# A change to a kernel

A Trainium2 kernel in raw Bass. Each change is traced through the code before it is run; then its result is given, and at the end why.

## The inputs

From the reference program:

~~~python
kernel_name = 'mk_rec_standalone_d1_rec_r8_d6fe87'
~~~

The reference program's inputs, by name, type and shape:

~~~text
r_dense_inputs: float32 [2048, 8]
r_sparse_inputs: int32 [2048, 3]
r_seq_inputs: int32 [2048, 40, 2]
r_item_inputs: int32 [2048, 2]
L0_rec_emb_sparse: float32 [3, 12500, 64]
L0_rec_emb_seq: float32 [2, 12500, 64]
L0_rec_att_W1: float32 [512, 80]
L0_rec_att_b1: float32 [80]
L0_rec_att_W2: float32 [80, 40]
L0_rec_att_b2: float32 [40]
L0_rec_att_Wf: float32 [40, 1]
L0_rec_att_bf: float32 [1]
L0_rec_bn_gamma: float32 [456]
L0_rec_bn_beta: float32 [456]
L0_rec_bn_mean: float32 [456]
L0_rec_bn_var: float32 [456]
L0_rec_ffn_W1: float32 [456, 80]
L0_rec_ffn_b1: float32 [80]
L0_rec_ffn_a1: float32 [80]
L0_rec_ffn_W2: float32 [80, 40]
L0_rec_ffn_b2: float32 [40]
L0_rec_ffn_a2: float32 [40]
L0_rec_out_W: float32 [40, 1]
L0_rec_out_b: float32 [1]
~~~

## The kernel

This version passes the check below. Parts that the changes do not touch are left out, as marked.

~~~python
from contextlib import ExitStack
import concourse.bass as bass
from concourse import mybir
F32 = mybir.dt.float32
I32 = mybir.dt.int32
ALU = mybir.AluOpType
ACT = mybir.ActivationFunctionType
AX = mybir.AxisListType
P = 128
MASKED = -2.0 ** 32 + 1
BN_EPS = 0.001
def build(nc, dense, sparse, seq, item, emb_sparse, emb_seq, att_w1, att_b1, att_w2, att_b2, att_wf, att_bf,
          bn_gamma, bn_beta, bn_mean, bn_var, ffn_w1, ffn_b1, ffn_a1, ffn_w2, ffn_b2, ffn_a2, out_w, out_b, identity, out):
    ROWS, L, NB = seq.shape
    V, E = emb_seq.shape[1:]
    NS, ND = sparse.shape[1], dense.shape[1]
    D = NB * E
    A1, A2 = att_w2.shape
    H1, H2 = ffn_w2.shape
    TILES = ROWS // P
    PAIRS = TILES // 2
    G = 4
    GROUPS = L // G
    N = G * P
    SEQ, NX = L * NB, L * NB + NB
    W = 2 * P
    EARLY = 7
    UP = 64
    assert D == P and A2 <= UP and TILES % 2 == 0 and GROUPS % 2 == 0 and EARLY == 7 and GROUPS == 10
    seq_table = emb_seq.rearrange("n v e -> (n v) e")
    sparse_table = emb_sparse.rearrange("n v e -> (n v) e")
    USER, ITEM, DENSE = (0, D), (D, D), (2 * D, ND)
    SPARSE_A, SPARSE_B = (2 * D + ND, 2 * E), (2 * D + ND + 2 * E, (NS - 2) * E)
    CHUNKS = [USER, ITEM, DENSE, SPARSE_A, SPARSE_B]
    ctx = ExitStack()
    with ctx:
        def sb(name, shape, dt=F32):
            return ctx.enter_context(nc.sbuf_tensor(name, shape, dt))
        def ps(name):
            return ctx.enter_context(nc.psum_tensor(name, [P, 512], F32))
        def sem(name):
            return ctx.enter_context(nc.semaphore(name))
        raw = sb("raw", [P, TILES + 1, NX], I32)
# ... lines 44 to 49 left out
        masked = [sb(f"masked{h}", [P, L], I32) for h in range(2)]
        masked_logit = sb("masked_logit", [P, L])
        hist = sb("hist", [P, 2, L * D])
        items = sb("items", [P, 2, D])
        sparse_rows = sb("sparse_rows", [P, TILES, NS * E])
        dense_rows = sb("dense_rows", [P, TILES, ND])
        dense_now = sb("dense_now", [P, ND])
        ident = sb("ident", [P, P])
# ... lines 58 to 66 left out
        fw1 = sb("fw1", [P, len(CHUNKS), H1])
        fb1 = sb("fb1", [H1, 1])
# ... lines 69 to 72 left out
        ow = sb("ow", [H2, 1])
        ob = sb("ob", [1, 1])
# ... lines 75 to 80 left out
        hist_t = sb("hist_t", [P, 2, N])
        prod_t = sb("prod_t", [P, 2, N])
        hidden1 = sb("hidden1", [A1, 2, N])
        hidden2 = sb("hidden2", [P, N // 2])
        item_t = sb("item_t", [P, P])
        item_part = sb("item_part", [A1, P])
        logit = sb("logit", [P, L])
# ... lines 88 to 93 left out
        rescale = sb("rescale", [P, 1])
        total = sb("total", [P, 1])
        inv_total = sb("inv_total", [P, 1])
        early_sum = sb("early_sum", [P, D])
        odd_sum = sb("odd_sum", [P, D])
        user = sb("user", [P, D])
        x = sb("x", [P, 3, P])
        part = sb("part", [H1, ROWS])
        x_sparse = sb("x_sparse", [P, 2, W])
        z1 = sb("z1", [H1, W])
        n1 = sb("n1", [H1, W])
        y1 = sb("y1", [H1, W])
        z2 = sb("z2", [H2, W])
        n2 = sb("n2", [H2, W])
        y2 = sb("y2", [H2, W])
        score = sb("score", [1, ROWS])
        turned = [ps(f"turned{s}") for s in range(2)]
        pre1 = [ps(f"pre1{s}") for s in range(2)]
        pre2 = ps("pre2")
        logits = ps("logits")
        small = ps("small")
        sums = ps("sums")
        even_acc, odd_acc = sums[:, 0:D], sums[:, D:2 * D]
        idx_loaded = sem("idx_loaded")
        idx_rest_loaded = sem("idx_rest_loaded")
        att_weights_loaded = sem("att_weights_loaded")
# ... lines 120 to 123 left out
        ident_ready = sem("ident_ready")
# ... lines 125 to 130 left out
        items_landed = [sem(f"items_landed{h}") for h in range(2)]
        sparse_landed = [sem(f"sparse_landed{p}") for p in range(PAIRS)]
        group_landed = [sem(f"group_landed{s}") for s in range(2)]
        last_landed = [sem(f"last_landed{h}") for h in range(2)]
        group_ready = sem("group_ready")
        tile_consumed = sem("tile_consumed")
        group_turned = sem("group_turned")
        group_copied = sem("group_copied")
# ... lines 139 to 141 left out
        hidden1_ready = sem("hidden1_ready")
# ... lines 143 to 157 left out
        sum_step = sem("sum_step")
        user_step = sem("user_step")
        user_ready = sem("user_ready")
        sparse_idx_step = sem("sparse_idx_step")
        sparse_idx_ready = sem("sparse_idx_ready")
        sparse_turned = sem("sparse_turned")
        sparse_copied = sem("sparse_copied")
        part_done = sem("part_done")
        part_ready = sem("part_ready")
        user_turned = sem("user_turned")
        user_copied = sem("user_copied")
# ... lines 169 to 175 left out
        score_done = sem("score_done")
        score_ready = sem("score_ready")
        def wait(eng, semaphore, count):
            eng.wait_ge(semaphore, count)
            eng.nop(nofuse=True)
        block = ctx.enter_context(nc.Block())
        @block.sync
        def _(sp):
# ... lines 184 to 186 left out
            with nc.allow_non_contiguous_dma(reason="short index rows and vectors by partition"):
# ... lines 188 to 209 left out
                for tile, vector in ((fb1, ffn_b1), (fa1, ffn_a1), (fb2, ffn_b2), (fa2, ffn_a2), (ob, out_b)):
                    sp.dma_start(tile[:, :], vector.rearrange("(p o) -> p o", o=1)).then_inc(ffn_weights_loaded, 16)
                sp.dma_start(fw2[:, :], ffn_w2).then_inc(ffn_weights_loaded, 16)
                sp.dma_start(ow[:, :], out_w).then_inc(ffn_weights_loaded, 16)
            sp.wait_ge(score_ready, PAIRS)
            sp.dma_start(out.rearrange("r o -> o r"), score[:, :]).then_inc(stored, 16)
            sp.wait_ge(stored, 16)
        ATT_LOADS = 16 * 8
        FFN_LOADS = 16 * (1 + 5 * len(CHUNKS) + 7)
        @block.gpsimd
        def _(gp):
            def gather(rows, table, index, landed):
                gp.indirect_dma_start(rows, None, table, bass.IndirectOffsetOnAxis(ap=index, axis=0)).then_inc(landed, 16)
            with gp.Fori(0, PAIRS) as pair:
                for half in range(2):
                    tile = pair * 2 + half
                    wait(gp, idx_ready, tile + 1)
                    wait(gp, tile_consumed, tile + 1)
                    for n in range(NB):
                        gather(items[:, half, n * E:(n + 1) * E], seq_table, idx[half][:, SEQ + n:SEQ + n + 1],
                               items_landed[half])
                    for g in range(GROUPS):
                        landed = last_landed[half] if g == GROUPS - 1 else group_landed[g % 2]
                        for k in range(G * NB):
                            if g > 0 and k == 6:
                                used = (GROUPS - (g - 1) % 2) // 2
                                gp.wait_ge(group_landed[(g - 1) % 2], 16 * G * NB * (tile * used + (g - 1) // 2 + 1))
                                gp.nop(nofuse=True).then_inc(group_ready, 1)
                            c = g * G * NB + k
                            gather(hist[:, half, c * E:(c + 1) * E], seq_table, idx[half][:, c:c + 1], landed)
            gp.wait_ge(sparse_idx_ready, 1)
            for tile in range(TILES):
                for n in range(NS):
                    gather(sparse_rows[:, tile, n * E:(n + 1) * E], sparse_table, idx_sparse[:, tile, n:n + 1],
                           sparse_landed[tile // 2])
        @block.tensor
        def _(pe):
            pe.sem_inc(tile_consumed, 2)
            pe.wait_ge(ident_ready, 16)
            pe.wait_ge(att_weights_loaded, ATT_LOADS)
            pe.wait_ge(w1_ready, 1)
            with pe.Fori(0, PAIRS) as pair:
                for half in range(2):
                    tile = pair * 2 + half
                    base = tile * GROUPS
                    def turn_group(g):
                        if g < GROUPS - 1:
                            pe.wait_ge(group_ready, tile * (GROUPS - 1) + (g + 1))
                        else:
                            pe.wait_ge(last_landed[half], 16 * G * NB * (pair + 1))
                        for j in range(G):
                            step = g * G + j
                            last = nc.tensor.transpose(turned[g % 2][:, j * P:(j + 1) * P],
                                                       hist[:, half, step * D:(step + 1) * D], ident[:, :])
                        last.then_inc(group_turned, 1)
                    def layer1(g):
                        pe.wait_ge(group_copied, base + (g + 1))
                        nc.tensor.matmul(pre1[g % 2][0:A1, :], w1_hist[:, :], hist_t[:, g % 2, :], start=True, stop=False)
                        pe.wait_ge(product_ready, base + (g + 1))
                        nc.tensor.matmul(pre1[g % 2][0:A1, :], w1_prod, prod_t[:, g % 2, :], start=False, stop=True)\
                            .then_inc(layer1_done, 1)
                    def layer2(g):
                        pe.wait_ge(hidden1_ready, base + (g + 1))
                        for k in range(2):
                            last = nc.tensor.matmul(pre2[UP * k:UP * (k + 1), 0:N // 2], w2[:, :],
                                                    hidden1[:, g % 2, k * N // 2:(k + 1) * N // 2], start=True, stop=True)
                        last.then_inc(layer2_done, 1)
                    def logits_of(g):
                        pe.wait_ge(hidden2_ready, base + (g + 1))
                        for j in range(2):
                            last = nc.tensor.matmul(logits[:, g * G + 2 * j:g * G + 2 * j + 2],
                                                    hidden2[:, j * P:(j + 1) * P], wf[:, :], start=True, stop=True)
                        return last
# ... lines 283 to 285 left out
                    nc.tensor.transpose(small[0:ND, 2 * P:3 * P], dense_now[:, :], ident[:, :]).then_inc(item_turned, 1)
                    pe.wait_ge(item_copied, tile + 1)
                    nc.tensor.matmul(small[0:A1, P:2 * P], w1_item[:, :], item_t[:, :], start=True, stop=True)\
                        .then_inc(item_part_done, 1)
                    turn_group(0)
                    for g in range(EARLY):
                        if g + 1 < EARLY:
                            turn_group(g + 1)
                        layer1(g)
                        if g >= 2:
                            logits_of(g - 2)
                        if g >= 1:
                            layer2(g - 1)
                    logits_of(EARLY - 2)
                    layer2(EARLY - 1)
                    logits_of(EARLY - 1).then_inc(early_logits_done, 1)
                    turn_group(EARLY)
                    layer1(EARLY)
                    layer2(EARLY)
                    logits_of(EARLY)
                    turn_group(EARLY + 1)
                    layer1(EARLY + 1)
                    turn_group(EARLY + 2)
                    layer1(EARLY + 2)
                    layer2(EARLY + 1)
                    logits_of(EARLY + 1)
                    layer2(EARLY + 2)
                    logits_of(EARLY + 2).then_inc(logits_done, 1)
                    pe.wait_ge(item_part_ready, tile + 1)
                    pe.wait_ge(user_ready, tile + 1)
                    nc.tensor.transpose(small[:, 3 * P:4 * P], user[:, :], ident[:, :]).then_inc(user_turned, 1)
                    for c in (1, 2, 0):
                        if c == 0:
                            pe.wait_ge(user_copied, tile + 1)
                            pe.sem_inc(tile_consumed, 1)
                        k = CHUNKS[c][1]
                        last = nc.tensor.matmul(logits[0:H1, P:2 * P], fw1[0:k, c, :], x[0:k, c, :], start=(c == 1),
                                                stop=(c == 0))
                    last.then_inc(part_done, 1)
                    pe.wait_ge(part_ready, tile + 1)
            def turn_sparse(p):
                pe.wait_ge(sparse_landed[p], 2 * 16 * NS)
                for h in range(2):
                    rows = sparse_rows[:, 2 * p + h, :]
                    nc.tensor.transpose(turned[0][:, h * P:(h + 1) * P], rows[:, 0:2 * E], ident[:, :])
                    last = nc.tensor.transpose(turned[0][0:SPARSE_B[1], W + h * P:W + (h + 1) * P], rows[:, 2 * E:NS * E],
                                               ident[:, :])
                last.then_inc(sparse_turned, 1)
# ... lines 334 to 341 left out
            def output(p):
                pe.wait_ge(y2_ready, p + 1)
                if p > 0:
                    pe.wait_ge(score_ready, p)
                nc.tensor.matmul(logits[0:1, 0:W], ow[:, :], y2[:, :], start=True, stop=True).then_inc(score_done, 1)
            for p in range(PAIRS):
                turn_sparse(p)
                if p > 0:
# ... lines 350 to 354 left out
            output(PAIRS - 1)
        @block.scalar
        def _(act):
            act.wait_ge(ffn_weights_loaded, FFN_LOADS)
            act.wait_ge(padded, 1)
            nc.scalar.activation(std[:, :], bn[:, 3, :], ACT.Sqrt, bias=eps[:, :]).then_inc(std_ready, 1)
            act.wait_ge(bn_ready, 1)
            def normalised(to, c, region):
                k = CHUNKS[c][1]
                return nc.scalar.activation(to, region, ACT.Identity, scale=bn_scale[0:k, c:c + 1],
                                            bias=bn_shift[0:k, c:c + 1])
            with act.Fori(0, PAIRS) as pair:
                for half in range(2):
                    tile = pair * 2 + half
                    base = tile * GROUPS
                    def copy_group(g, slot):
                        act.wait_ge(group_turned, base + (g + 1))
                        nc.scalar.copy(hist_t[:, slot, :], turned[slot][:, :]).then_inc(group_copied, 1)
                    def sigmoid1(g, slot):
                        act.wait_ge(item_added, base + (g + 1))
                        nc.scalar.activation(hidden1[:, slot, :], pre1[slot][0:A1, :], ACT.Sigmoid).then_inc(hidden1_ready, 1)
                    def sigmoid2(g):
                        act.wait_ge(layer2_done, base + (g + 1))
                        nc.scalar.activation(hidden2[:, :], pre2[:, 0:N // 2], ACT.Sigmoid, bias=b2[:, :])\
                            .then_inc(hidden2_ready, 1)
# ... lines 380 to 388 left out
                    sigmoid1(0, 0)
                    copy_group(2, 0)
                    sigmoid1(1, 1)
                    with act.Fori(0, (EARLY - 3) // 2) as step:
                        for s in range(2):
                            g = step * 2 + (2 + s)
                            sigmoid2(g - 2)
                            copy_group(g + 1, 1 - s)
                            sigmoid1(g, s)
                    sigmoid2(EARLY - 3)
                    sigmoid1(EARLY - 1, 0)
                    sigmoid2(EARLY - 2)
# ... lines 401 to 411 left out
                    copy_group(EARLY + 2, 1)
                    sigmoid2(EARLY + 1)
                    sigmoid1(EARLY + 2, 1)
                    sigmoid2(EARLY + 2)
                    act.preload_act_table(ACT.Exp)
                    act.wait_ge(max_ready, tile + 1)
                    nc.scalar.activation(rescale[:, :], neg_max_early[:, :], ACT.Exp, bias=neg_max[:, :], scale=-1.0)
                    nc.scalar.activation(weight[:, EARLY * G:L], logit[:, EARLY * G:L], ACT.Exp, bias=neg_max[:, :],
                                         accum_out=total_late[:, :]).then_inc(weights_ready, 1)
                    act.preload_act_table(ACT.Sigmoid)
                    act.wait_ge(user_turned, tile + 1)
                    normalised(x[:, 0, :], 0, small[:, 3 * P:4 * P]).then_inc(user_copied, 1)
                    wait(act, part_done, tile + 1)
                    nc.scalar.activation(part[:, bass.ds(tile * P, P)], logits[0:H1, P:2 * P], ACT.Identity, bias=fb1[:, :])\
                        .then_inc(part_ready, 1)
            def copy_sparse(p):
                act.wait_ge(sparse_turned, p + 1)
                k = SPARSE_B[1]
                normalised(x_sparse[:, 0, :], 3, turned[0][:, 0:W])
                normalised(x_sparse[0:k, 1, :], 4, turned[0][0:k, W:2 * W]).then_inc(sparse_copied, 1)
            def add_bias2(p):
                act.wait_ge(ffn2_done, p + 1)
                nc.scalar.activation(z2[:, :], pre2[0:H2, 0:W], ACT.Identity, bias=fb2[:, :]).then_inc(z2_ready, 1)
            def score_of(p):
                wait(act, score_done, p + 1)
                nc.scalar.activation(score[:, bass.ds(p * W, W)], logits[0:1, 0:W], ACT.Sigmoid, bias=ob[:, :])\
                    .then_inc(score_ready, 1)
            copy_sparse(0)
            with act.Fori(1, PAIRS) as p:
# ... lines 441 to 444 left out
            score_of(PAIRS - 1)
        @block.vector
        def _(dve):
            nc.vector.memset(w2[:, :], 0.0)
            nc.vector.memset(b2[:, :], 0.0)
            nc.vector.memset(wf[:, :], 0.0)
            nc.vector.memset(bn[:, :, :], 1.0)
# ... lines 452 to 472 left out
            dve.wait_ge(att_weights_loaded, ATT_LOADS)
            nc.vector.tensor_tensor(w1_item[:, :], w1_raw[:, 0, :], w1_raw[:, 2, :], ALU.add)
            nc.vector.tensor_tensor(w1_hist[:, :], w1_raw[:, 1, :], w1_raw[:, 2, :], ALU.subtract).then_inc(w1_ready, 1)
            v, r, t = (bn_x[:, i, :] for i in range(3))
            steps = [0]
            def settled(instruction):
                steps[0] += 1
                instruction.then_inc(bn_step, 1)
                dve.wait_ge(bn_step, steps[0])
# ... lines 482 to 505 left out
            with dve.Fori(0, PAIRS) as pair:
                for half in range(2):
                    tile = pair * 2 + half
                    base = tile * GROUPS
                    def product(g, slot):
                        dve.wait_ge(group_copied, base + (g + 1))
                        nc.vector.tensor_tensor(prod_t[:, slot, :].rearrange("p (l b) -> p l b", b=P),
                                                turned[slot][:, :].rearrange("p (l b) -> p l b", b=P),
                                                item_t[:, :].unsqueeze(1).broadcast_to([P, G, P]), ALU.mult)\
                            .then_inc(product_ready, 1)
                    def add_item(g, slot):
                        dve.wait_ge(layer1_done, base + (g + 1))
                        columns = pre1[slot][0:A1, :].rearrange("p (l b) -> p l b", b=P)
                        nc.vector.tensor_tensor(columns, columns, item_part[:, :].unsqueeze(1).broadcast_to([A1, G, P]),
                                                ALU.add).then_inc(item_added, 1)
                    row_numbers(tile + 1, 1 - half)
                    nc.vector.tensor_copy(dense_now[:, :], dense_rows[:, tile, :]).then_inc(dense_ready, 1)
                    wait(dve, item_copied, tile + 1)
                    product(0, 0)
                    product(1, 1)
                    wait(dve, item_part_ready, tile + 1)
                    add_item(0, 0)
                    product(2, 0)
                    add_item(1, 1)
                    with dve.Fori(0, (EARLY - 3) // 2) as step:
                        for s in range(2):
                            g = step * 2 + (2 + s)
                            product(g + 1, 1 - s)
                            add_item(g, s)
                    add_item(EARLY - 1, 0)
                    def masked_logits(part, step_before):
                        nc.vector.tensor_scalar(logit[:, part], logits[:, part], bf[:, :], None, ALU.add).then_inc(softmax_step, 1)
                        wait(dve, softmax_step, step_before + 1)
                        nc.vector.copy_predicated(logit[:, part], masked[half][:, part], masked_logit[:, part])\
                            .then_inc(softmax_step, 1)
                        dve.wait_ge(softmax_step, step_before + 2)
                    before = tile * L
                    def add_group(g, begin=(None, None)):
                        for k in range(G):
                            row = hist[:, half, (g * G + k) * D:(g * G + k + 1) * D]
                            column = g * G + k // 2 + 2 * (k % 2)
                            by = weight[:, column:column + 1]
                            acc = odd_acc if k % 2 else even_acc
                            if k < 2 and begin[k] == "empty":
                                nc.vector.tensor_scalar(acc, row, by, None, ALU.mult).then_inc(sum_step, 1)
                            elif k < 2 and begin[k] == "early_sum":
                                nc.vector.scalar_tensor_tensor(acc, row, by, early_sum[:, :], ALU.mult, ALU.add)\
                                    .then_inc(sum_step, 1)
                            else:
                                dve.wait_ge(sum_step, before + (g * G + k - 1))
                                nc.vector.scalar_tensor_tensor(acc, row, by, acc, ALU.mult, ALU.add).then_inc(sum_step, 1)
# ... lines 557 to 564 left out
                    add_group(1)
                    add_item(EARLY, EARLY % 2)
                    add_group(2)
                    add_group(3)
                    product(EARLY + 1, (EARLY + 1) % 2)
                    add_group(4)
                    add_group(5)
# ... lines 572 to 590 left out
                    add_group(EARLY, begin=("early_sum", "empty"))
                    dve.wait_ge(merge_step, tile * 2 + 2)
                    nc.vector.reciprocal(inv_total[:, :], total[:, :])
                    for g in range(EARLY + 1, GROUPS):
                        add_group(g)
                    dve.wait_ge(sum_step, before + L)
                    nc.vector.tensor_scalar(odd_sum[:, :], odd_acc, inv_total[:, :], None, ALU.mult).then_inc(user_step, 1)
                    dve.wait_ge(user_step, tile + 1)
                    nc.vector.scalar_tensor_tensor(user[:, :], even_acc, inv_total[:, :], odd_sum[:, :], ALU.mult, ALU.add)\
# ... lines 600 to 618 left out
INPUTS = ["r_dense_inputs", "r_sparse_inputs", "r_seq_inputs", "r_item_inputs", "L0_rec_emb_sparse", "L0_rec_emb_seq",
# ... lines 620 to 622 left out
def kernel(**inputs):
# ... lines 624 to 629 left out
    for name in INPUTS:
        a = _np.ascontiguousarray(inputs[name])
        arrays[f"in_{name}_dram"] = a
        args.append(nc.dram_tensor(f"in_{name}_dram", a.shape, _mybir.dt.from_np(a.dtype), kind="ExternalInput").ap())
    arrays["identity_dram"] = _np.eye(128, dtype=_np.float32)
    args.append(nc.dram_tensor("identity_dram", (128, 128), _mybir.dt.float32, kind="ExternalInput").ap())
    rows = inputs["r_dense_inputs"].shape[0]
    args.append(nc.dram_tensor("out_0_dram", (rows, 1), _mybir.dt.float32, kind="ExternalOutput").ap())
# ... lines 638 to 641 left out
~~~

## The check

Each version is built for the chip and then run in the instruction-level simulator with its race detector on. The run must end, and the outputs must be finite and agree with the reference within bounds. A version can fail by a data race, a semaphore race, a deadlock, NaN or inf, wrong values, a read of memory that it has not written, or a refusal by the build. The simulator fills memory that was never written with NaN and refuses most reads of bytes that still belong to an earlier tile.

## Change 1, to the kernel above

~~~diff
--- before.py
+++ after.py
@@ -3,6 +3,7 @@
 from concourse import mybir
 F32 = mybir.dt.float32
 I32 = mybir.dt.int32
+BF16 = mybir.dt.bfloat16
 ALU = mybir.AluOpType
 ACT = mybir.ActivationFunctionType
 AX = mybir.AxisListType
@@ -26,7 +27,21 @@
     W = 2 * P
     EARLY = 7
     UP = 64
+    MP = 3
+    LAST = GROUPS - 1
+    SD = L - MP
+    MC = MP * P
+    MK = MP * NB
+    VH = V // 2
+    CH = -(-VH // P)
+    FULL = VH // CH
+    SHORT = VH - FULL * CH
+    SPLITS = 3
+    HOTS = 14
+    PER = 6
+    assert FULL == P - 1 and 0 < SHORT < CH and (2 * CH) % HOTS == 0 and EARLY * PER < CH and V % 2 == 0 and MP == G - 1
     assert D == P and A2 <= UP and TILES % 2 == 0 and GROUPS % 2 == 0 and EARLY == 7 and GROUPS == 10
+    key_rows = nc.dram_tensor("key_rows", (2, (TILES + 1) * MK, P), F32).ap()
     seq_table = emb_seq.rearrange("n v e -> (n v) e")
     sparse_table = emb_sparse.rearrange("n v e -> (n v) e")
     USER, ITEM, DENSE = (0, D), (D, D), (2 * D, ND)
@@ -50,6 +65,19 @@
         masked = [sb(f"masked{h}", [P, L], I32) for h in range(2)]
         masked_logit = sb("masked_logit", [P, L])
         hist = sb("hist", [P, 2, L * D])
+        stage = sb("stage", [P, 2, CH * E])
+        split = [sb(f"split{n}", [P, CH, SPLITS, 2 * E], BF16) for n in range(NB)]
+        hot = stage.rearrange("p s e -> p (s e)").bitcast(BF16)[:, 0:HOTS * NB * MC].rearrange("p (h c) -> p h c", h=HOTS)
+        pool = stage.rearrange("p s e -> p (s e)")
+        spare = HOTS * NB * MC // 2
+        keys = [sb(f"keys{h}", [P, 2, NB * MC]) for h in range(2)]
+        RB, RC = 3, NB * MC // 3
+        rel = [sb(f"rel{h}", [P, RB, RC + 8], BF16) for h in range(2)]
+        lane = sb("lane", [P, 1], I32)
+        lane_key = sb("lane_key", [P, 1])
+        upper = sb("upper", [P, 1])
+        fold = sb("fold", [P, E])
+        picked = sb("picked", [P, NB, MC])
         items = sb("items", [P, 2, D])
         sparse_rows = sb("sparse_rows", [P, TILES, NS * E])
         dense_rows = sb("dense_rows", [P, TILES, ND])
@@ -81,7 +109,12 @@
         hist_t = sb("hist_t", [P, 2, N])
         prod_t = sb("prod_t", [P, 2, N])
         hidden1 = sb("hidden1", [A1, 2, N])
-        hidden2 = sb("hidden2", [P, N // 2])
+        hidden2 = pool[:, spare:spare + N // 2]
+        KEYS = (TILES + 1) * MK
+        early_use = prod_t.rearrange("p s n -> p (s n)")
+        key_raw = early_use[:, 0:KEYS].rearrange("p (t m) -> p t m", m=MK)
+        key_half = early_use[:, KEYS:3 * KEYS].rearrange("p (k m) -> p k m", k=2)
+        key_t = early_use[0:KEYS, 3 * KEYS:3 * KEYS + 2 * P].rearrange("r (k b) -> r k b", k=2)
         item_t = sb("item_t", [P, P])
         item_part = sb("item_part", [A1, P])
         logit = sb("logit", [P, L])
@@ -94,26 +127,22 @@
         rescale = sb("rescale", [P, 1])
         total = sb("total", [P, 1])
         inv_total = sb("inv_total", [P, 1])
-        early_sum = sb("early_sum", [P, D])
-        odd_sum = sb("odd_sum", [P, D])
-        user = sb("user", [P, D])
+        early_sum, odd_sum, user = (pool[:, spare + N // 2 + i * D:spare + N // 2 + (i + 1) * D] for i in range(3))
         x = sb("x", [P, 3, P])
+        sums = sb("sums", [P, 2, D])
         part = sb("part", [H1, ROWS])
-        x_sparse = sb("x_sparse", [P, 2, W])
-        z1 = sb("z1", [H1, W])
-        n1 = sb("n1", [H1, W])
-        y1 = sb("y1", [H1, W])
-        z2 = sb("z2", [H2, W])
-        n2 = sb("n2", [H2, W])
-        y2 = sb("y2", [H2, W])
-        score = sb("score", [1, ROWS])
+        x_sparse = pool[:, 0:2 * W].rearrange("p (k w) -> p k w", k=2)
+        z1, n1, y1 = (pool[0:H1, (2 + i) * W:(3 + i) * W] for i in range(3))
+        z2, n2, y2 = (pool[0:H2, (5 + i) * W:(6 + i) * W] for i in range(3))
+        score = pool[0:1, 8 * W:8 * W + ROWS]
+        assert 8 * W + ROWS <= spare and spare + N // 2 + 3 * D <= 2 * CH * E
         turned = [ps(f"turned{s}") for s in range(2)]
         pre1 = [ps(f"pre1{s}") for s in range(2)]
         pre2 = ps("pre2")
-        logits = ps("logits")
         small = ps("small")
-        sums = ps("sums")
-        even_acc, odd_acc = sums[:, 0:D], sums[:, D:2 * D]
+        grown = [ps(f"grown{n}") for n in range(NB)]
+        even_acc, odd_acc = sums[:, 0, :], sums[:, 1, :]
+        logits = small[:, 3 * P:3 * P + L]
         idx_loaded = sem("idx_loaded")
         idx_rest_loaded = sem("idx_rest_loaded")
         att_weights_loaded = sem("att_weights_loaded")
@@ -131,7 +160,10 @@
         items_landed = [sem(f"items_landed{h}") for h in range(2)]
         sparse_landed = [sem(f"sparse_landed{p}") for p in range(PAIRS)]
         group_landed = [sem(f"group_landed{s}") for s in range(2)]
+        eighth_landed = [sem(f"eighth_landed{h}") for h in range(2)]
         last_landed = [sem(f"last_landed{h}") for h in range(2)]
+        lane_numbered = sem("lane_numbered")
+        fold_ready = sem("fold_ready")
         group_ready = sem("group_ready")
         tile_consumed = sem("tile_consumed")
         group_turned = sem("group_turned")
@@ -160,6 +192,27 @@
         user_ready = sem("user_ready")
         sparse_idx_step = sem("sparse_idx_step")
         sparse_idx_ready = sem("sparse_idx_ready")
+        stage_cleared = sem("stage_cleared")
+        table_staged = [sem(f"table_staged{s}") for s in range(2)]
+        high_ready = sem("high_ready")
+        rest_ready = sem("rest_ready")
+        middle_ready = sem("middle_ready")
+        piece_ready = sem("piece_ready")
+        key_step = sem("key_step")
+        keys_ready = sem("keys_ready")
+        keys_turned = sem("keys_turned")
+        keys_copied = sem("keys_copied")
+        keys_stored = sem("keys_stored")
+        keys_landed = [sem(f"keys_landed{h}") for h in range(2)]
+        lanes_ready = sem("lanes_ready")
+        rel_ready = sem("rel_ready")
+        rel_used = sem("rel_used")
+        hot_ready = sem("hot_ready")
+        hot_used = sem("hot_used")
+        grown_done = sem("grown_done")
+        picked_ready = sem("picked_ready")
+        rows_turned = sem("rows_turned")
+        rows_copied = sem("rows_copied")
         sparse_turned = sem("sparse_turned")
         sparse_copied = sem("sparse_copied")
         part_done = sem("part_done")
@@ -211,6 +264,20 @@
                     sp.dma_start(tile[:, :], vector.rearrange("(p o) -> p o", o=1)).then_inc(ffn_weights_loaded, 16)
                 sp.dma_start(fw2[:, :], ffn_w2).then_inc(ffn_weights_loaded, 16)
                 sp.dma_start(ow[:, :], out_w).then_inc(ffn_weights_loaded, 16)
+            def load_keys(half, tile):
+                for kind in range(2):
+                    rows = key_rows[kind, bass.ds(tile * MK, MK), :].rearrange("m b -> (m b)")
+                    sp.dma_start(keys[half][:, kind, :], rows.unsqueeze(0).broadcast_to([P, MK * P]))\
+                        .then_inc(keys_landed[half], 16)
+            sp.wait_ge(keys_stored, 16)
+            load_keys(0, 0)
+            load_keys(1, 1)
+            with sp.Fori(0, PAIRS - 1) as pair:
+                for half in range(2):
+                    sp.wait_ge(picked_ready, pair * 2 + (half + 1))
+                    load_keys(half, pair * 2 + (half + 2))
+            sp.wait_ge(picked_ready, TILES - 1)
+            load_keys(0, TILES)
             sp.wait_ge(score_ready, PAIRS)
             sp.dma_start(out.rearrange("r o -> o r"), score[:, :]).then_inc(stored, 16)
             sp.wait_ge(stored, 16)
@@ -220,6 +287,7 @@
         def _(gp):
             def gather(rows, table, index, landed):
                 gp.indirect_dma_start(rows, None, table, bass.IndirectOffsetOnAxis(ap=index, axis=0)).then_inc(landed, 16)
+            gp.iota(lane[:, :], [[0, 1]], base=0, channel_multiplier=1).then_inc(lane_numbered, 1)
             with gp.Fori(0, PAIRS) as pair:
                 for half in range(2):
                     tile = pair * 2 + half
@@ -229,10 +297,15 @@
                         gather(items[:, half, n * E:(n + 1) * E], seq_table, idx[half][:, SEQ + n:SEQ + n + 1],
                                items_landed[half])
                     for g in range(GROUPS):
-                        landed = last_landed[half] if g == GROUPS - 1 else group_landed[g % 2]
-                        for k in range(G * NB):
-                            if g > 0 and k == 6:
-                                used = (GROUPS - (g - 1) % 2) // 2
+                        if g == LAST:
+                            landed = last_landed[half]
+                        elif g == LAST - 1:
+                            landed = eighth_landed[half]
+                        else:
+                            landed = group_landed[g % 2]
+                        for k in range(NB if g == LAST else G * NB):
+                            if 0 < g < LAST and k == 6:
+                                used = (LAST - 1) // 2
                                 gp.wait_ge(group_landed[(g - 1) % 2], 16 * G * NB * (tile * used + (g - 1) // 2 + 1))
                                 gp.nop(nofuse=True).then_inc(group_ready, 1)
                             c = g * G * NB + k
@@ -248,20 +321,50 @@
             pe.wait_ge(ident_ready, 16)
             pe.wait_ge(att_weights_loaded, ATT_LOADS)
             pe.wait_ge(w1_ready, 1)
+            pe.sem_inc(hot_used, HOTS)
+            pe.wait_ge(keys_ready, 1)
+            for kind in range(2):
+                last = nc.tensor.transpose(grown[1][0:(TILES + 1) * MK, kind * P:(kind + 1) * P], key_half[:, kind, :],
+                                           ident[:, :])
+            last.then_inc(keys_turned, 1)
+            pe.wait_ge(fold_ready, 1)
+            pe.wait_ge(keys_copied, 1)
             with pe.Fori(0, PAIRS) as pair:
                 for half in range(2):
                     tile = pair * 2 + half
                     base = tile * GROUPS
                     def turn_group(g):
-                        if g < GROUPS - 1:
-                            pe.wait_ge(group_ready, tile * (GROUPS - 1) + (g + 1))
+                        if g < LAST - 1:
+                            pe.wait_ge(group_ready, tile * (LAST - 1) + (g + 1))
+                        elif g == LAST - 1:
+                            pe.wait_ge(eighth_landed[half], 16 * G * NB * (pair + 1))
                         else:
-                            pe.wait_ge(last_landed[half], 16 * G * NB * (pair + 1))
-                        for j in range(G):
+                            pe.wait_ge(last_landed[half], 16 * NB * (pair + 1))
+                        for j in range(1 if g == LAST else G):
                             step = g * G + j
                             last = nc.tensor.transpose(turned[g % 2][:, j * P:(j + 1) * P],
                                                        hist[:, half, step * D:(step + 1) * D], ident[:, :])
+                        if g == LAST:
+                            pe.wait_ge(picked_ready, tile + 1)
+                            for n in range(NB):
+                                last = nc.tensor.matmul(turned[g % 2][n * E:(n + 1) * E, P:N], fold[:, :], picked[:, n, :],
+                                                        start=True, stop=True)
                         last.then_inc(group_turned, 1)
+                    def grow(first, end):
+                        for c in range(first, end):
+                            slot = (half * CH + c) % HOTS
+                            pe.wait_ge(hot_ready, tile * CH + (c + 1))
+                            for n in range(NB):
+                                for k in range(SPLITS):
+                                    last = nc.tensor.matmul(grown[n][:, 0:MC], split[n][:, c, k, :],
+                                                            hot[:, slot, n * MC:(n + 1) * MC],
+                                                            start=(c == 0 and k == 0), stop=(c == CH - 1 and k == SPLITS - 1))
+                            last.then_inc(hot_used, 1)
+                    def turn_rows():
+                        for j in range(MP):
+                            last = nc.tensor.transpose(grown[0][:, j * P:(j + 1) * P], hist_t[:, LAST % 2, (j + 1) * P:(j + 2) * P],
+                                                       ident[:, :])
+                        last.then_inc(rows_turned, 1)
                     def layer1(g):
                         pe.wait_ge(group_copied, base + (g + 1))
                         nc.tensor.matmul(pre1[g % 2][0:A1, :], w1_hist[:, :], hist_t[:, g % 2, :], start=True, stop=False)
@@ -287,39 +390,47 @@
                     pe.wait_ge(item_copied, tile + 1)
                     nc.tensor.matmul(small[0:A1, P:2 * P], w1_item[:, :], item_t[:, :], start=True, stop=True)\
                         .then_inc(item_part_done, 1)
+                    pe.wait_ge(piece_ready, 2 * NB)
+                    pe.wait_ge(rows_copied, tile + 1)
                     turn_group(0)
                     for g in range(EARLY):
                         if g + 1 < EARLY:
                             turn_group(g + 1)
+                        grow(g * PER, g * PER + 2)
                         layer1(g)
+                        grow(g * PER + 2, g * PER + 4)
                         if g >= 2:
                             logits_of(g - 2)
                         if g >= 1:
                             layer2(g - 1)
+                        grow(g * PER + 4, g * PER + 6)
                     logits_of(EARLY - 2)
                     layer2(EARLY - 1)
                     logits_of(EARLY - 1).then_inc(early_logits_done, 1)
                     turn_group(EARLY)
+                    grow(EARLY * PER, EARLY * PER + 3)
                     layer1(EARLY)
+                    grow(EARLY * PER + 3, CH)
                     layer2(EARLY)
                     logits_of(EARLY)
                     turn_group(EARLY + 1)
                     layer1(EARLY + 1)
                     turn_group(EARLY + 2)
                     layer1(EARLY + 2)
+                    turn_rows()
                     layer2(EARLY + 1)
                     logits_of(EARLY + 1)
                     layer2(EARLY + 2)
                     logits_of(EARLY + 2).then_inc(logits_done, 1)
                     pe.wait_ge(item_part_ready, tile + 1)
                     pe.wait_ge(user_ready, tile + 1)
-                    nc.tensor.transpose(small[:, 3 * P:4 * P], user[:, :], ident[:, :]).then_inc(user_turned, 1)
+                    nc.tensor.transpose(grown[1][:, 0:P], user[:, :], ident[:, :]).then_inc(user_turned, 1)
                     for c in (1, 2, 0):
                         if c == 0:
                             pe.wait_ge(user_copied, tile + 1)
                             pe.sem_inc(tile_consumed, 1)
                         k = CHUNKS[c][1]
-                        last = nc.tensor.matmul(logits[0:H1, P:2 * P], fw1[0:k, c, :], x[0:k, c, :], start=(c == 1),
+                        last = nc.tensor.matmul(small[0:H1, P:2 * P], fw1[0:k, c, :], x[0:k, c, :], start=(c == 1),
                                                 stop=(c == 0))
                     last.then_inc(part_done, 1)
                     pe.wait_ge(part_ready, tile + 1)
@@ -343,7 +454,7 @@
                 pe.wait_ge(y2_ready, p + 1)
                 if p > 0:
                     pe.wait_ge(score_ready, p)
-                nc.tensor.matmul(logits[0:1, 0:W], ow[:, :], y2[:, :], start=True, stop=True).then_inc(score_done, 1)
+                nc.tensor.matmul(small[0:1, 0:W], ow[:, :], y2[:, :], start=True, stop=True).then_inc(score_done, 1)
             for p in range(PAIRS):
                 turn_sparse(p)
                 if p > 0:
@@ -355,6 +466,37 @@
             output(PAIRS - 1)
         @block.scalar
         def _(act):
+            act.sem_inc(rows_copied, 1)
+            def load_piece(q):
+                n, first, slot = q // 2, q % 2 * VH, q % 2
+                body = emb_seq[n, first:first + FULL * CH, :].rearrange("(p c) e -> p (c e)", c=CH)
+                tail = emb_seq[n, first + FULL * CH:first + VH, :].rearrange("c e -> (c e)").unsqueeze(0)
+                act.dma_start(stage[0:112, slot, :], body[0:112, :]).then_inc(table_staged[slot], 16)
+                act.dma_start(stage[112:FULL, slot, :], body[112:FULL, :]).then_inc(table_staged[slot], 16)
+                act.dma_start(stage[FULL:P, slot, 0:SHORT * E], tail).then_inc(table_staged[slot], 16)
+            def split_piece(q, k):
+                n, h, slot = q // 2, q % 2, q % 2
+                return nc.scalar.copy(split[n][:, :, k, h * E:(h + 1) * E], stage[:, slot, :].rearrange("p (c e) -> p c e", e=E))
+            act.wait_ge(idx_loaded, 32)
+            act.wait_ge(stage_cleared, 1)
+            load_piece(0)
+            load_piece(1)
+            act.wait_ge(keys_turned, 1)
+            nc.scalar.copy(key_t[:, :, :], grown[1][0:(TILES + 1) * MK, 0:2 * P].rearrange("r (k b) -> r k b", k=2))\
+                .then_inc(keys_copied, 1)
+            act.wait_ge(keys_copied, 1)
+            act.dma_start(key_rows.rearrange("k r b -> r k b"), key_t[:, :, :]).then_inc(keys_stored, 16)
+            for n in range(NB):
+                for h in range(2):
+                    act.wait_ge(table_staged[h], 48 * (n + 1))
+                    split_piece(2 * n + h, 0).then_inc(high_ready, 1)
+                for h in range(2):
+                    act.wait_ge(rest_ready, 2 * n + h + 1)
+                    split_piece(2 * n + h, 1).then_inc(middle_ready, 1)
+                for h in range(2):
+                    if n + 1 < NB:
+                        act.wait_ge(piece_ready, 2 * n + h + 1)
+                        load_piece(2 * (n + 1) + h)
             act.wait_ge(ffn_weights_loaded, FFN_LOADS)
             act.wait_ge(padded, 1)
             nc.scalar.activation(std[:, :], bn[:, 3, :], ACT.Sqrt, bias=eps[:, :]).then_inc(std_ready, 1)
@@ -363,6 +505,12 @@
                 k = CHUNKS[c][1]
                 return nc.scalar.activation(to, region, ACT.Identity, scale=bn_scale[0:k, c:c + 1],
                                             bias=bn_shift[0:k, c:c + 1])
+            def relate(half):
+                return nc.scalar.activation(rel[half][:, :, 0:RC], keys[half][:, 0, :].rearrange("p (a b) -> p a b", a=RB),
+                                            ACT.Identity, bias=lane_key[:, :])
+            act.wait_ge(lanes_ready, 1)
+            act.wait_ge(keys_landed[0], 32)
+            relate(0).then_inc(rel_ready, 1)
             with act.Fori(0, PAIRS) as pair:
                 for half in range(2):
                     tile = pair * 2 + half
@@ -389,12 +537,13 @@
                     sigmoid1(0, 0)
                     copy_group(2, 0)
                     sigmoid1(1, 1)
-                    with act.Fori(0, (EARLY - 3) // 2) as step:
-                        for s in range(2):
-                            g = step * 2 + (2 + s)
-                            sigmoid2(g - 2)
-                            copy_group(g + 1, 1 - s)
-                            sigmoid1(g, s)
+                    for g in range(2, EARLY - 1):
+                        sigmoid2(g - 2)
+                        copy_group(g + 1, 1 - g % 2)
+                        sigmoid1(g, g % 2)
+                    act.wait_ge(keys_landed[1 - half], 32 * (pair + (1 + half)))
+                    act.wait_ge(rel_used, tile + 1)
+                    relate(1 - half).then_inc(rel_ready, 1)
                     sigmoid2(EARLY - 3)
                     sigmoid1(EARLY - 1, 0)
                     sigmoid2(EARLY - 2)
@@ -412,6 +561,8 @@
                     copy_group(EARLY + 2, 1)
                     sigmoid2(EARLY + 1)
                     sigmoid1(EARLY + 2, 1)
+                    act.wait_ge(rows_turned, tile + 1)
+                    nc.scalar.copy(hist[:, half, SD * D:L * D], grown[0][:, 0:MC]).then_inc(rows_copied, 1)
                     sigmoid2(EARLY + 2)
                     act.preload_act_table(ACT.Exp)
                     act.wait_ge(max_ready, tile + 1)
@@ -420,9 +571,9 @@
                                          accum_out=total_late[:, :]).then_inc(weights_ready, 1)
                     act.preload_act_table(ACT.Sigmoid)
                     act.wait_ge(user_turned, tile + 1)
-                    normalised(x[:, 0, :], 0, small[:, 3 * P:4 * P]).then_inc(user_copied, 1)
+                    normalised(x[:, 0, :], 0, grown[1][:, 0:P]).then_inc(user_copied, 1)
                     wait(act, part_done, tile + 1)
-                    nc.scalar.activation(part[:, bass.ds(tile * P, P)], logits[0:H1, P:2 * P], ACT.Identity, bias=fb1[:, :])\
+                    nc.scalar.activation(part[:, bass.ds(tile * P, P)], small[0:H1, P:2 * P], ACT.Identity, bias=fb1[:, :])\
                         .then_inc(part_ready, 1)
             def copy_sparse(p):
                 act.wait_ge(sparse_turned, p + 1)
@@ -434,7 +585,7 @@
                 nc.scalar.activation(z2[:, :], pre2[0:H2, 0:W], ACT.Identity, bias=fb2[:, :]).then_inc(z2_ready, 1)
             def score_of(p):
                 wait(act, score_done, p + 1)
-                nc.scalar.activation(score[:, bass.ds(p * W, W)], logits[0:1, 0:W], ACT.Sigmoid, bias=ob[:, :])\
+                nc.scalar.activation(score[:, bass.ds(p * W, W)], small[0:1, 0:W], ACT.Sigmoid, bias=ob[:, :])\
                     .then_inc(score_ready, 1)
             copy_sparse(0)
             with act.Fori(1, PAIRS) as p:
@@ -445,6 +596,10 @@
             score_of(PAIRS - 1)
         @block.vector
         def _(dve):
+            dve.sem_inc(rel_used, 1)
+            for slot in range(2):
+                last = nc.vector.memset(stage[3 * P // 4:P, slot, SHORT * E:CH * E], 0.0)
+            last.then_inc(stage_cleared, 1)
             nc.vector.memset(w2[:, :], 0.0)
             nc.vector.memset(b2[:, :], 0.0)
             nc.vector.memset(wf[:, :], 0.0)
@@ -473,6 +628,41 @@
             dve.wait_ge(att_weights_loaded, ATT_LOADS)
             nc.vector.tensor_tensor(w1_item[:, :], w1_raw[:, 0, :], w1_raw[:, 2, :], ALU.add)
             nc.vector.tensor_tensor(w1_hist[:, :], w1_raw[:, 1, :], w1_raw[:, 2, :], ALU.subtract).then_inc(w1_ready, 1)
+            dve.wait_ge(lane_numbered, 1)
+            nc.vector.tensor_scalar(upper[:, :], lane[:, :], float(E), None, ALU.is_ge)
+            nc.vector.tensor_scalar(lane_key[:, :], lane[:, :], -float(CH), None, ALU.mult).then_inc(lanes_ready, 1)
+            dve.wait_ge(ident_ready, 16)
+            nc.vector.tensor_tensor(fold[:, :], ident[:, 0:E], ident[:, E:2 * E], ALU.add).then_inc(fold_ready, 1)
+            key_steps = [0]
+            def key_done(instruction):
+                key_steps[0] += 1
+                instruction.then_inc(key_step, 1)
+                dve.wait_ge(key_step, key_steps[0])
+            chosen = raw[:, :, SD * NB:L * NB]
+            upper_half, key = (key_half[:, k, :].rearrange("p (t n j) -> p t j n", n=NB, j=MP) for k in (1, 0))
+            as_read = key_raw[:, :, :].rearrange("p t (j n) -> p t j n", n=NB)
+            dve.wait_ge(idx_rest_loaded, 48)
+            key_done(nc.vector.tensor_scalar(key_raw[:, :, :], chosen, 0.0, float(V), ALU.is_lt, ALU.mult))
+            key_done(nc.vector.tensor_tensor(key_raw[:, :, :], key_raw[:, :, :], chosen, ALU.add))
+            key_done(nc.vector.tensor_scalar(key_raw[:, :, :], key_raw[:, :, :], 0.0, float(V - 1), ALU.max, ALU.min))
+            for t in range(TILES + 1):
+                last = nc.vector.tensor_scalar(upper_half[:, t, :, :], as_read[:, t, :, :], float(VH), None, ALU.is_ge)
+            key_done(last)
+            for t in range(TILES + 1):
+                last = nc.vector.scalar_tensor_tensor(key[:, t, :, :], upper_half[:, t, :, :], -float(VH), as_read[:, t, :, :],
+                                                      ALU.mult, ALU.add)
+            last.then_inc(keys_ready, 1)
+            for n in range(NB):
+                for h in range(2):
+                    dve.wait_ge(high_ready, 2 * n + h + 1)
+                    whole = stage[:, h, :].rearrange("p (c e) -> p c e", e=E)
+                    nc.vector.tensor_tensor(whole, whole, split[n][:, :, 0, h * E:(h + 1) * E], ALU.subtract)\
+                        .then_inc(rest_ready, 1)
+                for h in range(2):
+                    dve.wait_ge(middle_ready, 2 * n + h + 1)
+                    whole = stage[:, h, :].rearrange("p (c e) -> p c e", e=E)
+                    nc.vector.tensor_tensor(split[n][:, :, 2, h * E:(h + 1) * E], whole, split[n][:, :, 1, h * E:(h + 1) * E],
+                                            ALU.subtract).then_inc(piece_ready, 1)
             v, r, t = (bn_x[:, i, :] for i in range(3))
             steps = [0]
             def settled(instruction):
@@ -518,21 +708,42 @@
                         columns = pre1[slot][0:A1, :].rearrange("p (l b) -> p l b", b=P)
                         nc.vector.tensor_tensor(columns, columns, item_part[:, :].unsqueeze(1).broadcast_to([A1, G, P]),
                                                 ALU.add).then_inc(item_added, 1)
+                    def heat(first, end):
+                        for c in range(first, end):
+                            slot = (half * CH + c) % HOTS
+                            dve.wait_ge(hot_used, tile * CH + (c + 1))
+                            last = nc.vector.tensor_scalar(hot[:, slot, :], rel[half][:, :, 0:RC], float(c), None, ALU.is_equal)
+                            last.then_inc(hot_ready, 1)
+                        if end == CH:
+                            dve.wait_ge(hot_ready, tile * CH + CH)
+                            dve.sem_inc(rel_used, 1)
+                    def pick():
+                        dve.wait_ge(hot_used, tile * CH + (CH + HOTS))
+                        for n in range(NB):
+                            last = nc.vector.scalar_tensor_tensor(picked[:, n, :], keys[half][:, 1, n * MC:(n + 1) * MC],
+                                                                  upper[:, :], grown[n][:, 0:MC], ALU.is_equal, ALU.mult)
+                        last.then_inc(picked_ready, 1)
+                    dve.wait_ge(rel_ready, tile + 1)
+                    heat(0, 9)
                     row_numbers(tile + 1, 1 - half)
                     nc.vector.tensor_copy(dense_now[:, :], dense_rows[:, tile, :]).then_inc(dense_ready, 1)
                     wait(dve, item_copied, tile + 1)
                     product(0, 0)
                     product(1, 1)
+                    heat(9, 12)
                     wait(dve, item_part_ready, tile + 1)
                     add_item(0, 0)
                     product(2, 0)
+                    heat(12, 15)
                     add_item(1, 1)
-                    with dve.Fori(0, (EARLY - 3) // 2) as step:
-                        for s in range(2):
-                            g = step * 2 + (2 + s)
-                            product(g + 1, 1 - s)
-                            add_item(g, s)
+                    heat(15, 18)
+                    for g in range(2, EARLY - 1):
+                        product(g + 1, 1 - g % 2)
+                        heat(PER * g + 6, PER * g + 9)
+                        add_item(g, g % 2)
+                        heat(PER * g + 9, PER * g + 12)
                     add_item(EARLY - 1, 0)
+                    heat(PER * EARLY, CH)
                     def masked_logits(part, step_before):
                         nc.vector.tensor_scalar(logit[:, part], logits[:, part], bf[:, :], None, ALU.add).then_inc(softmax_step, 1)
                         wait(dve, softmax_step, step_before + 1)
@@ -565,6 +776,7 @@
                     add_group(1)
                     add_item(EARLY, EARLY % 2)
                     add_group(2)
+                    pick()
                     add_group(3)
                     product(EARLY + 1, (EARLY + 1) % 2)
                     add_group(4)
@@ -591,8 +803,10 @@
                     add_group(EARLY, begin=("early_sum", "empty"))
                     dve.wait_ge(merge_step, tile * 2 + 2)
                     nc.vector.reciprocal(inv_total[:, :], total[:, :])
-                    for g in range(EARLY + 1, GROUPS):
+                    for g in range(EARLY + 1, LAST):
                         add_group(g)
+                    dve.wait_ge(rows_copied, tile + 2)
+                    add_group(LAST)
                     dve.wait_ge(sum_step, before + L)
                     nc.vector.tensor_scalar(odd_sum[:, :], odd_acc, inv_total[:, :], None, ALU.mult).then_inc(user_step, 1)
                     dve.wait_ge(user_step, tile + 1)
~~~

### Trace

1. The diff, in order.
- Constants: MP=3, LAST=9, SD=37, MC=384, MK=MP*NB, CH, HOTS=14, PER=6; DRAM `key_rows`.
- SBUF: `stage`, `split`, `keys`, `rel`, `lane`, `lane_key`, `upper`, `fold`, `picked`; `hot`, `hidden2`, `early_sum`, `odd_sum`, `user`, FFN buffers and `score` become views of `stage`; key scratch becomes a view of `prod_t`; `sums` moves to SBUF.
- PSUM: banks `logits` and `sums` go, `grown[n]` come; `logits` becomes columns 384..423 of `small`.
- Semaphores: `eighth_landed`, table, key, hot, rel, picked and rows families.
- sync: key loads. gpsimd: iota, `group_ready` count, fewer gathers in group 9.
- tensor: key transposes, `grow`, fold matmuls, `turn_rows`, moved `user` and part outputs.
- scalar: table loads and splits, `relate`, rows copy, unrolled loop. vector: clearing, keys, residuals, `heat`, `pick`, late wait.

2. Shapes. D == P with NB = 2 gives E = 64, and the shape of `seq` gives L = 40. Eight one-bank names, 2+2+1+1+2, need exactly eight banks, so PSUM fits. `EARLY * PER < CH` and `(2*CH) % 14 == 0` make CH a multiple of 7, at least 49. At 49, `stage` is 2*49*64 = 6272 words; `hot` takes 14*768/2 = 5376; `hidden2` 256 and three D rows 384 end at 6016. A full SBUF total cannot be formed from the printed lines; large new items are `split` at 75264 bytes and `stage` at 25088.

3. Gather counts. `group_ready` rises for g=1..8, eight per tile, and the tensor side waits `tile * (LAST - 1) + (g + 1)`, 1..8 for tile 0. `used` = 4: each slot serves four groups. Group 8 waits 16*8*(pair+1) on its own semaphore, group 9 waits 16*2*(pair+1). Later increments for the same half are behind `tile_consumed`. Counts agree.

4. Are steps 37..39 read before written? Group 9 transposes only j=0, step 36, which two gathers fill. Columns P:N of `turned[1]` come from `fold.T @ picked`, after `picked_ready`. `turn_rows` reads `hist_t[:, 1, ...]` after `layer1(9)` has waited for the copy. The scalar copy fills `hist` 37*128..5119, and `add_group(LAST)` waits `rows_copied` at tile+2, which is the initial one plus this tile's copy. Each byte has a writer.

5. Key order. `chosen` holds (j n); keys are stored (t n j), so row t*6+n*3+j becomes columns n*384+j*128+b of `keys`. `zip`-like order `(1, 0)` puts the upper flag in kind 1 and the local key in kind 0, matching `pick` and `relate`. The initial table row of a partition is p*CH, so key - CH*p equals c only on the right lane. Does bf16 `rel` spoil equality? Values 0..48 are exact; large ones round but cannot round into that range. Three bf16 pieces leave a negligible residue.

6. Padding lane. Partition 127 loads only SHORT*E words. The memset covers partitions 96..127 beyond SHORT*E in both slots, and the loads wait `stage_cleared`. For the second table the leftover is 0 - 0 = 0. No NaN enters a matmul.

7. Table staging. For n=0, `high_ready` 1,2, `rest_ready` 1,2, `middle_ready` 1,2, `piece_ready` 1,2; the next load of slot h waits `2*n+h+1`. For n=1 the staged wait is 96. The residual write follows the scalar read by `high_ready`, and `split` piece 1 is read after `middle_ready`. The tensor engine waits `piece_ready` 4.

8. Hot ring. Chunk i waits `hot_used` >= i+1 with 14 given, so i-13 uses must be done; i=14 needs chunk 0 used. The slot `(half * CH + c) % HOTS` is continuous since 98 is a multiple of 14. `pick` waits CH+14, all used. `rel_used` at tile t means t finished tiles, so `rel[1-half]` is free.

9. Can the three engines lock? Tile 0: vector heats 0..8, products 0 and 1, heats 9..11. Tensor turns 0 and 1, grows 0..1, `layer1(0)`, grows 2..5, turns 2, grows 6..7, `layer1(1)`, grows 8..11. `add_item(0)` needs only `layer1(0)`; `product(2,0)` needs turn 2, reached with chunk 5. Heat 14 then needs one use. Middle, g=4: product 5 needs turn 5, reached after grow 23, while 29 is heated; heat 32 needs 19 uses. Last: `add_item(6)` follows grow 37 with 41 heated; heat 48 needs 35 uses. `pick` follows `add_item(7)`, after which tensor grows 45..48 unhindered. No cycle; the product of group 7 lies in left-out lines.

10. `grown` accumulation. `start` occurs only at c=0,k=0 and no other write enters either bank until `picked_ready`. `turn_rows` overwrites bank 0 after it; the next tile's first grow waits `rows_copied` tile+1. `user` goes to bank 1 and its reader is awaited through `user_copied`. Key transposes there are awaited through `keys_copied`.

11. Shared `small` bank. The Trainium skill's PSUM page says two engines on one bank and quadrant collide even at disjoint columns. `logits_of(0)` needs `sigmoid2(0)`, behind the scalar engine's earlier item reads if those stand in the left-out lines. Early masking precedes `add_item(7)`, which `logits_of(7)` needs. Late masking precedes `user_ready`, before the part matmuls; `part_ready` precedes the next tile. The same page's zero-region rule matters for the part chain: no other `start` in `small` falls inside it, because `user` moved away. Closed.

12. Aliases. Key scratch in `prod_t`: `product` follows `rel_ready`, which follows keys landing, which follows `keys_stored`. `hidden2` is first written after tensor passed `piece_ready`. `x_sparse` and FFN views follow the final grow through `sparse_turned`. `keys[half]` reloads wait `picked_ready`; `keys[0]` gets PAIRS+1 loads, meeting the last wait 32*(PAIRS+1).

13. Legality. `heat` gives a [P,768] output from a [P,3,256] input: equal element counts, and no printed line shows a refusal. `pick` takes one PSUM tensor. `upper` has no increment of its own, yet `rel_ready` follows `lanes_ready`, whose producer comes later on the same queue.

14. No fault was found. The riskiest access is `logits` inside `small`, closed by the `hidden2_ready` and `user_ready` waits. Remaining doubt lies in the unseen index loads behind counts 32 and 48, total space and the unequal operand ranks. Forecast: it passes.

Verdict before the run: it passes the check (chance of passing: 75 in 100).

### Result

The version passed the check. It also gave the right result on a Trainium2 chip.

## Why change 1 passed

A near version failed with a data race:

~~~text
PsumBankConflict: PSUM bank conflict (core 0): PE WRITE(pre2) and the earlier DVE WRITE(pre2) both use PSUM bank 4, partitions 0-31, and nothing orders them: the earlier instruction is DVE instruction #167 and engine PE is only synchronized with DVE instructions through #163.
[cut]
~~~

From that version to this one:

~~~diff
--- before.py
+++ after.py
@@ -130,4 +130,5 @@
         early_sum, odd_sum, user = (pool[:, spare + N // 2 + i * D:spare + N // 2 + (i + 1) * D] for i in range(3))
         x = sb("x", [P, 3, P])
+        sums = sb("sums", [P, 2, D])
         part = sb("part", [H1, ROWS])
         x_sparse = pool[:, 0:2 * W].rearrange("p (k w) -> p k w", k=2)
@@ -141,5 +142,5 @@
         small = ps("small")
         grown = [ps(f"grown{n}") for n in range(NB)]
-        even_acc, odd_acc = pre2[:, N // 2:N // 2 + D], pre2[:, N // 2 + D:N // 2 + 2 * D]
+        even_acc, odd_acc = sums[:, 0, :], sums[:, 1, :]
         logits = small[:, 3 * P:3 * P + L]
         idx_loaded = sem("idx_loaded")
@@ -424,5 +425,5 @@
                     pe.wait_ge(item_part_ready, tile + 1)
                     pe.wait_ge(user_ready, tile + 1)
-                    nc.tensor.transpose(small[:, 3 * P:4 * P], user[:, :], ident[:, :]).then_inc(user_turned, 1)
+                    nc.tensor.transpose(grown[1][:, 0:P], user[:, :], ident[:, :]).then_inc(user_turned, 1)
                     for c in (1, 2, 0):
                         if c == 0:
@@ -571,5 +572,5 @@
                     act.preload_act_table(ACT.Sigmoid)
                     act.wait_ge(user_turned, tile + 1)
-                    normalised(x[:, 0, :], 0, small[:, 3 * P:4 * P]).then_inc(user_copied, 1)
+                    normalised(x[:, 0, :], 0, grown[1][:, 0:P]).then_inc(user_copied, 1)
                     wait(act, part_done, tile + 1)
                     nc.scalar.activation(part[:, bass.ds(tile * P, P)], small[0:H1, P:2 * P], ACT.Identity, bias=fb1[:, :])\
~~~

The easiest place to break is the home of the attention sums. `grown` needs two PSUM banks, so the old `sums` bank goes; the eight names left fill eight banks. The line that keeps it right is `sums = sb("sums", [P, 2, D])`, with `even_acc, odd_acc = sums[:, 0, :], sums[:, 1, :]`.

The near version put both accumulators in columns 256 to 511 of `pre2`, the bank whose columns 0 to 255 `layer2` writes. Its message names a PE write and DVE write #167 in bank 4, partitions 0-31, with PE synchronized only through #163. The pair is likely a `layer2` matmul and an `add_group` accumulation. `layer2(EARLY)` waits only `hidden1_ready`, which leads back to `add_item(EARLY, EARLY % 2)`; vector then continues with `add_group(2)`.

The deciding rule, which the message applies by bank and partitions and the PSUM skill page states in full, is that two engines' accesses to one bank and quadrant need an order even at disjoint columns. The earlier kernel was protected by the accumulators' own bank.

In the passing version, printed attention accesses to `pre2` are `layer2` and `sigmoid2`; each `logits_of` waits `hidden2_ready` before the next `layer2`. The version also gave the right result on the chip.

The trace in hindsight. The forecast was right, but no step decided the shown risk: step 1 noted "`sums` moves to SBUF" and no later step traced `pre2`. Step 11 stated the same-bank rule, but applied it only to `small`.

Step 11 gives a false reason, "because `user` moved away": the `user` transpose is issued before the `c` loop opens the part chain, so it stands outside the chain whichever bank holds it. The other recounted numbers hold.

Step 11 also rests on left-out lines for the item reads and the calls of `masked_logits`; step 9 leaves the product of group 7 there. The pass settles step 14's doubts for this build: total space, the index loads behind counts 32 and 48, and the unequal operand ranks.

To carry over. When a change frees PSUM banks by moving accumulators, list every engine that touches the new bank and quadrant, disjoint columns included, and find the wait between each pair; in SBUF the accumulators leave that PSUM rule.
